# A change to a kernel

A Trainium2 kernel in raw Bass. Each change is traced through the code before it is run; then its result is given, and at the end why.

## The inputs

From the reference program:

~~~python
kernel_name = 'mk_recurrent_d1_jaxref_r8_281d79'
~~~

The reference program's inputs, by name, type and shape:

~~~text
L0_attn_x: float32 [16, 256, 128]
L0_attn_Wq: float32 [128, 128]
L0_attn_Aq: float32 [128, 8]
L0_attn_Bq: float32 [8, 128]
L0_attn_Wk: float32 [128, 128]
L0_attn_Ak: float32 [128, 8]
L0_attn_Bk: float32 [8, 128]
L0_attn_Wv: float32 [128, 128]
L0_attn_Av: float32 [128, 8]
L0_attn_Bv: float32 [8, 128]
L0_attn_Wp: float32 [128, 128]
L0_ffn_W1: float32 [8, 128, 512]
L0_ffn_b1: float32 [8, 512]
L0_ffn_W2: float32 [8, 512, 128]
L0_ffn_b2: float32 [8, 128]
L0_ffn_Wr: float32 [128, 8]
L0_ffn_br: float32 [8]
~~~

## The kernel

This version passes the check below. Parts that the changes do not touch are left out, as marked.

~~~python
from contextlib import ExitStack
import numpy as np
import concourse.bass as bass
import concourse.mybir as mybir
F32 = mybir.dt.float32
BF16 = mybir.dt.bfloat16
I32 = mybir.dt.int32
U32 = mybir.dt.uint32
ALU = mybir.AluOpType
ACT = mybir.ActivationFunctionType
AX = mybir.AxisListType
P = 128
NB, T, D = 16, 256, 128
NT = NB * T // P
H, DH = 16, 8
NP = H // 2
BLK = 64
# ... lines 18 to 20 left out
E, HID = 8, 512
VL = BLK
NC_H = HID // P
W2, NB1, CROW = HID, HID + NC_H * D, HID + NC_H * D + NC_H
WB = CROW + D
SLOT_TILES = (NB * T + E * (P - 1)) // P
SLOT_ROWS = (SLOT_TILES + 3) // 4 * 4
EPS = 1e-5
LN_GROUPS = (slice(0, 4), slice(4, 16), slice(16, NT))
NEG = -1e30
# ... lines 31 to 49 left out
GROUPS = ((0, 1), (2, 3), (4, 5), (6, 7), (8, 9), (10,))
NG = len(GROUPS)
BURSTS = ((0, 1, 2, 3), (4, 5, 6, 7), (8, 9, 10))
NPV = len(BURSTS)
BURST_OF = {u: n for n, units in enumerate(BURSTS) for u in units}
BURST_AT = {2: (0, 0), 4: (0, 1), 0: (1, 2)}
# ... lines 56 to 78 stand in the diff
MOMENTS_FIRST = {(0, u): 13 + u for u in range(3, NU)} | {(1, u): 24 + u for u in range(8)}
# ... lines 80 to 87 stand in the diff
LOAD_AT = {divmod(FIRST_LOAD + c, NG): c for c in range(CHUNKS)}
GATE_AT = {divmod(FIRST_LOAD + 2 + c, NG): c for c in range(CHUNKS)}
PRODUCT_AT = {divmod(i * NG + g + 1, NG): c for (i, g), c in GATE_AT.items()}
GATED_AT = {max(divmod(i * NG + g + 1, NG), (2 * c + 3, 0)): c for (i, g), c in PRODUCT_AT.items() if c < CHUNKS - 1}
POOL_ADDS = 4
STORE_AT = {divmod(i * NG + g + 2, NG): c for (i, g), c in GATED_AT.items()}
def bank_uses():
# ... lines 95 to 110 left out
    for i in range(NB):
        for g, units in enumerate(GROUPS):
            for u in units:
                act.append(("scores", i, u))
# ... lines 115 to 136 left out
            if (i, g) == CROW_AT:
                vec.append(("crow",))
            if (i, g) == CROW_SPREAD_AT:
                vec += [("crow", 0), ("crow", 1)]
# ... lines 141 to 151 left out
def program(nc, x, w_dense, lora, br, b1, w_experts, const_f32, const_bf16, const_rows, zero_rows, out):
    x_tiles = x.rearrange("b (j p) d -> p (b j) d", p=P)
    out_tiles = out.rearrange("b (j p) d -> p (b j) d", p=P)
    xn_dram = nc.dram_tensor("normalised_rows", [NT * P, D], F32).ap()
    xn_tiles = xn_dram.rearrange("(n p) d -> p n d", p=P)
    y_dram = nc.dram_tensor("expert_rows", [(NT + SLOT_ROWS) * P, D], F32).ap()
# ... lines 158 to 160 left out
    with ctx:
        def sb(name, shape, dt=F32):
            return ctx.enter_context(nc.sbuf_tensor(name, shape, dt))
        def sem(name):
# ... lines 165 to 171 stand in the diff
        iota_tile = cf[0:1, 2 * P + 8:2 * P + 8 + SLOT_TILES]
        of_half = cf[:, 2 * P + 50:2 * P + 52]
        iota_slot = cf[:, 2 * P + 8:2 * P + 8 + SLOT_ROWS]
# ... lines 175 to 188 stand in the diff
        wp_sb = dense[:, 3 * P:4 * P]
        wr_sb = dense[:, 4 * P:4 * P + E]
        w_eff = sb("w_eff", [P, 2, P])
        w_v = sb("w_v", [P, 2, BLK])
        hT = sb("hT", [P, 2, NC_H, P])
        lora_sb = hT[0:RANK, :, :, :].rearrange("p r c k -> p (r c k)")[:, 0:7 * P]
# ... lines 195 to 200 left out
        zeros = sb("zeros", [P, D])
        eps = sb("eps", [P, 1])
        x_all = sb("x_all", [P, NT, D])
        xn_all = sb("xn_all", [P, NT, D])
        xnT_all = sb("xnT_all", [P, NB, T])
        s_all = xnT_all[:, :, :].rearrange("p b (j d) -> p (b j) d", d=D)
# ... lines 207 to 214 left out
        r32 = sb("r32", [P, 6, NT])
        r32i = sb("r32i", [P, 2, NT], I32)
        r40 = sb("r40", [P, 2, SLOT_ROWS])
        r8 = sb("r8", [P, 8, E])
        r8i = sb("r8i", [P, 2, E], I32)
        te_cmp = sb("te_cmp", [1, SLOT_TILES, E])
        te_f = sb("te_f", [1, 2, SLOT_TILES])
# ... lines 222 to 234 left out
        o_tok = sb("o_tok", [P, 2, D])
        o2T = sb("o2T", [P, 2 * P])
        w_all = sb("w_all", [P, E, WB])
        w_slots = sb("w_slots", [P, 3, WB])
        w_slot = [w_slots[:, r] for r in range(3)]
        xs_slot = sb("xs_slot", [P, 2, 4, D])
# ... lines 241 to 247 stand in the diff
        rt = xs_slot[:, :, :, :].rearrange("p r j d -> p (r j d)")[:, 0:3 * NT * E].rearrange("p (c n) -> p c n", c=3)
        y_slot = sb("y_slot", [P, 3, D])
        y_tok = xn_all
        gate_e = [w_slot[r][:, 0:CHUNK * D].rearrange("p (j d) -> p j d", d=D) for r in range(2)]
# ... lines 252 to 258 stand in the diff
            gathered0 gathered1 gathered2 gathered3 gathered4 gathered5 gathered6 gathered7 tanh_done gate_done gated_done
            added added_vec last_done stored""".split()
        S = {n: sem(n) for n in names}
        vec_full, vec_empty = ([sem(f"vec_{n}{k}") for k in range(4)] for n in ("full", "empty"))
        act_full, act_empty = ([sem(f"act_{n}{k}") for k in range(3)] for n in ("full", "empty"))
# ... lines 264 to 266 left out
        def lens(unit):
            n, pairs = UNITS[unit]
            return n, pairs, BLK * (n + 1)
        def wait_vec_full(eng, *key):
            k, use = VEC[key]
            eng.wait_ge(vec_full[k], use + 1)
            return vec_bank[k], vec_empty[k]
        def wait_act_full(eng, *key):
            k, use = ACTS[key]
            eng.wait_ge(act_full[k], use + 1)
            return act_bank[k], act_empty[k]
        def wait_vec_emptied(eng, *key):
            k, use = VEC[key]
            eng.wait_ge(vec_empty[k], use + 1)
# ... lines 281 to 291 left out
        def load_const_rows(eng, c, s0, s1):
            for j in range(2):
                eng.dma_start(qk_all[CONST_SLOT + j::ROW_STEP, s0:s1].rearrange("x b p s t -> x b (p s t)"),
                              const_rows[j].unsqueeze(1).to_broadcast([P // ROW_STEP, s1 - s0, 2 * NP * T])).then_inc(S[f"const_rows{c}"], 16)
        block = ctx.enter_context(nc.Block())
        @block.sync
        def _(sp):
# ... lines 299 to 301 left out
            sp.dma_start(cf[:, 0:P], const_f32[:, 0:P]).then_inc(S["ident_in"], 16)
            load_x(1, 4, 8)
            sp.dma_start(cb[:, :], const_bf16).then_inc(S["masks_in"], 16)
            sp.dma_start(cf[:, P:], const_f32[:, P:]).then_inc(S["constants_in"], 16)
            load_x(2, 8, 16)
            def clear_max_rows(b):
                wait_act_emptied(sp, "scores", b - STACKS, NU - 1)
# ... lines 309 to 317 left out
            def keep_rows(c):
# ... lines 319 to 322 left out
                sp.dma_start(xn_tiles[:, 8 * c:8 * (c + 1), :], xn_all[:, 8 * c:8 * (c + 1), :]).then_inc(S["rows_kept"], 16)
# ... lines 324 to 336 left out
            def load_expert(e):
                sp.dma_start(w_all[:, e, 0:NB1], w_experts[e]).then_inc(S["experts_in"], 16)
            def load_y(c):
# ... lines 340 to 342 left out
                tiles = slice(CHUNK * c, CHUNK * (c + 1))
                sp.dma_start(y_tok[:, tiles, :], y_tiles[:, tiles, :]).then_inc(S[f"gathered{c}"], 16)
            def store_out(c):
# ... lines 346 to 349 left out
                tiles = slice(CHUNK * c, CHUNK * (c + 1))
                sp.dma_start(out_tiles[:, tiles, :], y_tok[:, tiles, :]).then_inc(S["stored"], 16)
            for i in range(NB):
                for g in range(NG):
# ... lines 354 to 371 left out
                    if (i, g) in KEEP_ROWS_AT:
                        keep_rows(KEEP_ROWS_AT[i, g])
# ... lines 374 to 377 left out
            for c in range(CHUNKS - 1):
                if c not in STORE_AT.values() or [at for at, n in STORE_AT.items() if n == c][0] >= (NB, 0):
# ... lines 380 to 386 left out
        def _(pool):
            pool.memset(eps[:, :], EPS)
            pool.memset(zeros[:, :], 0.0).then_inc(S["zero_src"], 1)
            for r in range(2):
                pool.memset(v_diag[r][:, :, :, :], 0.0).then_inc(S["vd_zero"], 1)
# ... lines 392 to 394 left out
            def third_part(b):
                r = b % PART_BUFS
                wait(pool, f"q3_out{r}", 16 * COPIES[2] * (b // PART_BUFS))
                pool.wait_ge(S["part2_done"], b + 1)
# ... lines 399 to 407 stand in the diff
                    pool.wait_ge(S["rows_done"], 1)
                    pool.wait_ge(S["rows_kept"], 16 * 4)
                if q >= 2:
                    wait_act_full(pool, "rows", q - 2)
                pool.indirect_dma_start(xs_slot[:, q % 2, t % 4, :], None, xn_dram[:, :],
                                        bass.IndirectOffsetOnAxis(from_row[:, t:t + 1], axis=0)).then_inc(S[f"xs_in{t % 8}"], 16)
            def scatter_y(t):
                wait_vec_emptied(pool, "y", t)
                if t == 0:
                    pool.wait_ge(S["tokens_done"], 1)
                pool.indirect_dma_start(y_dram[:, :], bass.IndirectOffsetOnAxis(token_of[:, t:t + 1], axis=0),
                                        y_slot[:, t % 3, :], None).then_inc(S[f"y_out{t % 3}"], 16)
            def add_x(c):
                pool.wait_ge(S["gated_done"], c + 1)
                tiles = slice(CHUNK * c, CHUNK * (c + 1))
                pool.tensor_tensor(y_tok[:, tiles, :], y_tok[:, tiles, :], x_all[:, tiles, :], ALU.add).then_inc(S["added"], 1)
            pool.wait_ge(S["nmr_done"], 1)
            normalise(3)
            pool.wait_ge(S["vd_zero"], 2)
            pool.wait_ge(S["constants_in"], 16)
            for r in range(2):
                pool.tensor_copy(v_halves[r][:, :, :, DH], of_half.unsqueeze(1).to_broadcast([P, NBLK * NP, 2])).then_inc(S["vd_one"], 1)
# ... lines 430 to 440 left out
                if n >= 16:
                    normalise(n)
            for i in range(NB):
# ... lines 444 to 455 stand in the diff
                            scatter_y(t - 1)
            for c in range(POOL_ADDS):
                add_x(c)
        @block.scalar
        def _(act):
# ... lines 461 to 463 left out
            act.activation(ln[:, 7, 0:1], zeros[:, 0:1], ACT.Sqrt)
            load_const_rows(act, 0, 0, 1)
            def deviation(group):
                g = LN_GROUPS[group]
                act.wait_ge(S["var_done"], group + 1)
                act.activation(ln[:, 4, g], ln[:, 3, g], ACT.Sqrt, bias=eps[:, :], scale=1.0 / D).then_inc(S["std_done"], 1)
# ... lines 470 to 472 left out
            def keep_xT(m):
                b0, b1 = XT[m]
                bank, emptied = wait_act_full(act, "xT", m)
                act.activation(xnT_all[:, b0:b1, :].rearrange("p b t -> p (b t)"), bank[:, 0:(b1 - b0) * T], ACT.Copy).then_inc(emptied, 1)
            def first_part(b):
                r = b % PART_BUFS
                bank, _ = wait_vec_full(act, "qk", b)
                wait(act, f"q1_out{r}", 16 * COPIES[0] * (b // PART_BUFS))
                act.activation(parts[:, r, 0], bank[:, :].rearrange("p (s t) -> p s t", s=2), ACT.Copy).then_inc(S["part1_done"], 1)
            def second_part(b):
# ... lines 483 to 485 left out
                act.activation(parts[:, r, 1], rem[:, b % 2], ACT.Copy).then_inc(S["part2_done"], 1)
            def keep_v(b):
                wait(act, "pv_ps", (b - 1) * NPV)
                bank, emptied = wait_act_full(act, "v", b)
# ... lines 490 to 494 left out
                last.then_inc(emptied, 1)
            def max_rows(b):
                r = b % 2
                wait(act, f"max_in{r}", 16 * (b // 2))
                bank, emptied = wait_act_full(act, "nmax", b)
                act.activation(nmaxT[r][:, :], bank[0:2 * MAX_PARTS * NP, 0:T], ACT.Copy).then_inc(emptied, 1)
            def counts():
                bank, emptied = wait_act_full(act, "counts")
                act.activation(tile_counts[:, :, :], bank[:, 0:2].unsqueeze(2).to_broadcast([P, 2, P]), ACT.Copy).then_inc(emptied, 1)
# ... lines 504 to 516 left out
            act.wait_ge(S["vd_one"], 2)
# ... lines 518 to 534 left out
            def out_o2T(b):
                bank, emptied = wait_act_full(act, "o2T", b)
                if b > 0:
                    wait_act_full(act, "s", b - 1)
                act.activation(o2T[:, :], bank[:, 0:2 * P], ACT.Copy).then_inc(emptied, 1)
            def out_s(b):
                bank, emptied = wait_act_full(act, "s", b)
                act.activation(s_all[:, 2 * b:2 * b + 2, :], bank[:, 0:2 * D].rearrange("p (j d) -> p j d", d=D), ACT.Copy, scale=0.5).then_inc(emptied, 1)
            def gate_tanh(c):
                tiles = slice(CHUNK * c, CHUNK * (c + 1))
                act.wait_ge(S[f"gathered{c}"], 16)
                wait(act, "gate_done", c - 1)
                act.activation(gate_e[c % 2], y_tok[:, tiles, :], ACT.Tanh, scale=0.5).then_inc(S["tanh_done"], 1)
            def turn_rows(q):
                bank, emptied = wait_act_full(act, "rows", q)
                tiles = min(4, SLOT_TILES - 4 * q)
                act.activation(xsT_slot[:, q % 2, 0:tiles, :].rearrange("p j k -> p (j k)"), bank[:, 0:tiles * P], ACT.Copy).then_inc(emptied, 1)
            def copy_weights(t):
                e = act.value_load(tile_expert[0:1, t:t + 1], min_val=0, max_val=E - 1)
# ... lines 554 to 559 stand in the diff
                    wait_vec_full(act, "o_tok", b - 1)
                act.activation(oT[:, :], pv_bank[:, :], ACT.Copy).then_inc(S["oT_done"], 1)
            for i in range(NB):
                for g, units in enumerate(GROUPS):
                    for u in units:
# ... lines 565 to 568 left out
                        bank, emptied = wait_act_full(act, "scores", i, u)
                        act.activation(probs[:, m % PROBS, 0:w], bank[:, 0:w], ACT.Exp).then_inc(emptied, 1)
# ... lines 571 to 582 left out
                        keep_v(i + 1)
                    if i > 0 and g == OUT:
                        out_s(i - 1)
                    if (i, g) == ROWS_PLACE:
# ... lines 587 to 600 stand in the diff
                        if t + 1 < SLOT_TILES:
                            copy_weights(t + 1)
                    if (i, g) in GATE_AT:
                        gate_tanh(GATE_AT[i, g])
# ... lines 605 to 607 left out
        def _(dve):
            seq = [0]
            def then(ins):
                seq[0] += 1
                ins.then_inc(S["dve_seq"], 1)
                dve.wait_ge(S["dve_seq"], seq[0])
# ... lines 614 to 618 left out
            def unit_max(b, u):
                n, pairs, ln_u = lens(u)
                bank, emptied = wait_vec_full(dve, "max", b, u)
                dve.tensor_reduce(row_max[b % 2][:, n, pairs[0]:pairs[-1] + 1],
                                  bank[:, 0:ln_u * len(pairs)].rearrange("p (c k) -> p c k", k=ln_u), AX.X, ALU.max).then_inc(emptied, 1)
            def between(group, k):
                if group == 1 and k in (1, 4, 7):
                    unit_max(0, k // 3)
                if group == 2 and k in (1, 4, 7):
                    unit_max(1, 8 + k // 3)
            def follow(ins, group, k):
                seq[0] += 1
                ins.then_inc(S["dve_seq"], 1)
                between(group, k)
                dve.wait_ge(S["dve_seq"], seq[0])
            def statistics(group):
# ... lines 635 to 640 left out
                dve.scalar_tensor_tensor(ln[:, 3, g], ln[:, 1, g], 0.25 * D, ln[:, 2, g], ALU.mult, ALU.add).then_inc(S["var_done"], 1)
# ... lines 642 to 650 left out
                dve.scalar_tensor_tensor(nmr[:, g], ln[:, 0, g], -0.5, rstd[:, g], ALU.mult, ALU.mult).then_inc(S["nmr_done"], 1)
                dve.wait_ge(S["nmr_done"], group + 1)
            def normalise(n):
                dve.tensor_scalar(xn_all[:, n, :], x_all[:, n, :], rstd[:, n:n + 1], nmr[:, n:n + 1], ALU.mult, ALU.add).then_inc(S["xn_vec"], 1)
            def remainder(b):
                r = b % 2
                bank, emptied = wait_vec_full(dve, "qk", b)
                dve.wait_ge(S["part1_done"], b + 1)
                wait(dve, "part3_done", b - 1)
                dve.tensor_tensor(rem[:, r], bank[:, :].rearrange("p (s t) -> p s t", s=2), parts[:, b % PART_BUFS, 0], ALU.subtract).then_inc(emptied, 1)
# ... lines 661 to 671 left out
            dve.tensor_scalar(w_eff[:, 0, :], w_eff[:, 0, :], float(DH) ** -0.5, None, ALU.mult).then_inc(S["w_eff_done"], 1)
# ... lines 673 to 678 left out
            def max_parts(b, n):
                r = b % 2
                if n == 0:
# ... lines 682 to 686 left out
                    dve.tensor_scalar(nmax[r][:, :, 0, :], row_max[r][:, :, :], -1.0, None, ALU.mult).then_inc(S["nmax1"], 1)
                if n == 1:
                    dve.wait_ge(S["nmax1"], b + 1)
                    dve.scalar_tensor_tensor(nmax_rem[:, :, :], row_max[r][:, :, :], -1.0, nmax[r][:, :, 0, :],
                                             ALU.mult, ALU.subtract).then_inc(S["nmax_r"], 1)
# ... lines 692 to 698 left out
            m3 = [rt[:, c, :].rearrange("p (n e) -> p n e", e=E) for c in range(3)]
            iota3 = iota8.unsqueeze(1).to_broadcast(shape)
            def keep_logits(m):
                b0, b1 = XT[m]
                tiles = slice(2 * b0, 2 * b1)
                bank, emptied = wait_vec_full(dve, "logits", m)
# ... lines 705 to 707 left out
                dve.tensor_tensor(logits[:, tiles, :], bank[:, 0:2 * (b1 - b0) * E].rearrange("p (n e) -> p n e", e=E),
                                  br_sb[:, :].unsqueeze(1).to_broadcast([P, 2 * (b1 - b0), E]), ALU.add).then_inc(emptied, 1)
            def choose():
                for m in range(NX):
                    wait_vec_emptied(dve, "logits", m)
                then(dve.tensor_reduce(r32[:, 0, :], logits[:, :, :], AX.X, ALU.max))
                then(dve.tensor_tensor(m3[0], logits[:, :, :], r32[:, 0, :].unsqueeze(2).to_broadcast(shape), ALU.is_equal))
# ... lines 715 to 728 stand in the diff
                bank, emptied = wait_vec_full(dve, "rank")
                dve.tensor_tensor(m3[1], bank[:, 0:NT * E].rearrange("p (n e) -> p n e", e=E),
# ... lines 731 to 741 stand in the diff
                                       r32[:, 4, :].unsqueeze(2).to_broadcast(hot), ALU.is_equal))
            def tile_numbers():
# ... lines 744 to 753 stand in the diff
                dve.scalar_tensor_tensor(r40[:, 1, :], bank[:, SLOT_ROWS:2 * SLOT_ROWS], float(P), r40[:, 0, :], ALU.mult, ALU.add).then_inc(emptied, 1)
                wait_vec_emptied(dve, "ids")
                dve.tensor_scalar(from_row[:, :], r40[:, 1, :], -1.0, 0.0, ALU.add, ALU.max).then_inc(S["rows_done"], 1)
                then(dve.scalar_tensor_tensor(r40[:, 0, :], r40[:, 1, :], 0.0, spare_ids, ALU.is_equal, ALU.mult))
# ... lines 758 to 766 stand in the diff
                dve.wait_ge(S["b1_in"], 16)
                dve.tensor_scalar(w_all[:, :, NB1:CROW], b1_sb[:, :, :], -1.0, None, ALU.mult).then_inc(S["b1_done"], 1)
                then(dve.tensor_scalar(b1_cols, b1_sb[:, :, :].unsqueeze(3).to_broadcast([P, E, NC_H, E]), 0.0, None, ALU.max))
# ... lines 770 to 772 left out
            for b in range(2):
                for u in range(3, NU) if b == 0 else range(8):
                    unit_max(b, u)
# ... lines 776 to 782 left out
                    if (b, u) == (1, 7):
                        then(last)
# ... lines 785 to 788 left out
            def divide(b, second):
# ... lines 790 to 794 left out
                else:
# ... lines 796 to 798 left out
                    dve.tensor_tensor(o_tok[:, :, :].rearrange("p j (c d) -> p (j c) d", d=DH), ov[:, :, 0:DH],
                                      rz[:, :].unsqueeze(2).to_broadcast([P, 2 * H, DH]), ALU.mult).then_inc(vec_empty[k], 1)
            def relu(t):
# ... lines 802 to 804 left out
                dve.tensor_tensor(hT[:, t % 2], vec_bank[k][:, :].rearrange("p (c k) -> p c k", c=NC_H),
                                  w_slot[t % 3][:, NB1:CROW].unsqueeze(2).to_broadcast([P, NC_H, P]), ALU.max).then_inc(vec_empty[k], 1)
            def keep_y(t):
# ... lines 808 to 820 stand in the diff
                dve.scalar_tensor_tensor(y_tok[:, tiles, :], gate_e[c % 2], 1.0, y_tok[:, tiles, :], ALU.add, ALU.mult).then_inc(S["gate_done"], 1)
            def gated(c, tiles):
                wait_act_emptied(dve, "s", (tiles.stop - 1) // 2)
                dve.wait_ge(S["gate_done"], c + 1)
                dve.tensor_tensor(y_tok[:, tiles, :], y_tok[:, tiles, :], s_all[:, tiles, :], ALU.mult).then_inc(S["gated_done"], 1)
            def add_x(c, tiles):
                dve.wait_ge(S["gated_done"], c + 1)
# ... lines 828 to 834 stand in the diff
                        divide(i - 1, False)
                    if g < 2 and i + 1 < NB:
                        max_parts(i + 1, 2 * g)
# ... lines 838 to 841 left out
                    for m in LOGITS_AT.get((i, g), ()):
                        keep_logits(m)
                    if (i, g) == CHOOSE_AT:
# ... lines 845 to 869 stand in the diff
                        if t < SLOT_TILES:
                            relu(t)
                        if t > 0:
# ... lines 873 to 875 left out
                    if (i, g) in GATED_AT:
                        c = GATED_AT[i, g]
                        gated(c, slice(CHUNK * c, CHUNK * (c + 1)))
                        if c >= POOL_ADDS:
                            add_x(c, slice(CHUNK * c, CHUNK * (c + 1)))
            divide(NB - 1, False)
            divide(NB - 1, True)
            gated(CHUNKS - 1, slice(NT - 4, NT - 2))
            add_x(CHUNKS - 1, slice(NT - 4, NT - 2))
            tiles = slice(NT - 2, NT)
            bank, _ = wait_act_full(dve, "s", NB - 1)
            then(dve.scalar_tensor_tensor(y_tok[:, tiles, :], bank[:, 0:2 * D].rearrange("p (j d) -> p j d", d=D), 0.5,
                                          y_tok[:, tiles, :], ALU.mult, ALU.mult))
            dve.tensor_tensor(y_tok[:, tiles, :], y_tok[:, tiles, :], x_all[:, tiles, :], ALU.add).then_inc(S["last_done"], 1)
        @block.tensor
        def _(pe):
# ... lines 892 to 903 left out
            def warm(count, bank):
                for n in range(count):
                    pe.matmul(bank[:, :], cold[:, 0:P], cold.unsqueeze(1).to_broadcast([P, 2, 2 * D]), start=True, stop=True)
            warm(8, vec_bank[3])
            pe.wait_ge(S["dense_in"], 32)
            for n in range(3):
                last = pe.matmul(pv_bank[:, n * P:(n + 1) * P], lora_b[:, n, :], lora_a[:, n, :], start=(n == 0), stop=True,
                                 skip_group_check=True)
            last.then_inc(S["lora_ps"], 1)
            def normalised(n):
                for sem_name, tiles in (("xn_vec", NORM_VEC), ("xn_act", NORM_ACT), ("xn_pool", NORM_POOL)):
                    if n in tiles:
                        pe.wait_ge(S[sem_name], tiles.index(n) + 1)
# ... lines 917 to 936 left out
            def route(m):
# ... lines 938 to 940 left out
                for n in range(2 * (b1 - b0)):
                    last = pe.matmul(bank[:, n * E:(n + 1) * E], xnT_all[:, b0 + n // 2, n % 2 * P:(n % 2 + 1) * P], wr_sb,
                                     start=(n == 0), stop=True, skip_group_check=True)
                last.then_inc(full, 1)
            def count_tiles():
                pe.wait_ge(S["onehot_done"], 1)
                bank, full = begin_act("counts")
                oh = onehot_b[:, :, :].rearrange("p n e -> p (n e)")
                for h in range(2):
                    last = pe.matmul(bank[:, h:h + 1], oh[:, h * P:(h + 1) * P], one_b, start=(h == 0), stop=True, skip_group_check=True)
                last.then_inc(full, 1)
            def rank():
                wait_act_emptied(pe, "counts")
                bank, full = begin_vec("rank")
                pe.matmul(bank[:, 0:NT * E], before_b, onehot_b[:, :, :].rearrange("p n e -> p (n e)"), start=True, stop=False,
                          skip_group_check=True)
                for h in range(2):
                    for c0, c1 in ((0, NT * E), (NT * E, (NT + 1) * E)):
                        last = pe.matmul(bank[:, c0:c1], tile_counts[:, h, :], later_b[:, h, c0:c1], start=False, stop=(h == 1), skip_group_check=True)
                last.then_inc(full, 1)
            def slot_tokens():
# ... lines 962 to 971 stand in the diff
            def stack_ready(b):
                if b < 3:
                    pe.wait_ge(S[f"const_rows{b}"], 16 * 2)
# ... lines 975 to 978 left out
            def max_pair(b, u, c, bank):
                n, pairs, ln_u = lens(u)
                q, k, p = q_stack[b % STACKS], k_stack[b % STACKS], pairs[c]
                for a in range(2):
                    rows, to = slice(HALF * a, HALF * (a + 1)), slice(HALF * (1 - a), HALF * (2 - a))
                    pe.matmul(bank[to, c * ln_u:(c + 1) * ln_u], q[rows, p, n * BLK:(n + 1) * BLK], k[rows, p, 0:(n + 1) * BLK],
                              start=(c == 0), stop=False, skip_group_check=True)
            def max_mask(u, bank, full):
                n, pairs, ln_u = lens(u)
                for a in range(2):
                    rows, to = slice(HALF * a, HALF * (a + 1)), slice(HALF * (1 - a), HALF * (2 - a))
                    last = pe.matmul(bank[to, 0:ln_u * len(pairs)].rearrange("p (c k) -> p c k", k=ln_u)[:, :, n * BLK:], ident_b[rows, rows],
                                     mask_qk[rows].unsqueeze(1).to_broadcast([HALF, len(pairs), BLK]), start=False, stop=True,
                                     skip_group_check=True)
# ... lines 993 to 1001 left out
            def scores_mask(u, bank, full):
                n, pairs, ln_u = lens(u)
                for a in range(2):
                    rows = slice(HALF * a, HALF * (a + 1))
                    last = pe.matmul(bank[rows, 0:ln_u * len(pairs)].rearrange("p (c k) -> p c k", k=ln_u)[:, :, 0:BLK], ident_b[rows, rows],
                                     mask_kq[rows].unsqueeze(1).to_broadcast([HALF, len(pairs), BLK]), start=False, stop=True,
                                     skip_group_check=True)
# ... lines 1009 to 1016 left out
            def scores(b, u):
# ... lines 1018 to 1032 left out
            def values(b, burst):
# ... lines 1034 to 1037 left out
                for w in BURSTS[burst]:
                    n, pairs, ln_u = lens(w)
                    kb = NBLK - 1 - n
                    wait_act_emptied(pe, "scores", b, w)
                    for c, p in enumerate(pairs):
                        j, half = p % 4, p // 4
                        last = pe.matmul(pv_bank[32 * j:32 * j + 32, half * T + kb * BLK:(half + 1) * T], v_diag[b % 2][:, kb, p, :],
                                         probs[:, (b * NU + w) % PROBS, c * ln_u:(c + 1) * ln_u], start=(kb == 0 and half == 0), stop=(kb == NBLK - 1),
                                         skip_group_check=True)
# ... lines 1047 to 1081 left out
            def hidden(t):
# ... lines 1083 to 1085 left out
                for c in range(NC_H):
                    last = pe.matmul(bank[:, c * P:(c + 1) * P], w_slot[t % 3][:, c * P:(c + 1) * P], xsT_slot[:, t // 4 % 2, t % 4, :],
                                     start=(c == 0), stop=True, skip_group_check=True)
                last.then_inc(full, 1)
            def output(t):
                wait_vec_emptied(pe, "hidden", t)
                bank, full = begin_vec("y", t)
                for c in range(NC_H):
                    last = pe.matmul(bank[:, 0:D], hT[:, t % 2, c, :], w_slot[t % 3][:, W2 + c * D:W2 + (c + 1) * D],
                                     start=(c == 0), stop=(c == NC_H - 1))
                last.then_inc(full, 1)
            def constant_rows():
# ... lines 1098 to 1100 left out
                bank, full = begin_vec("crow")
                for e in range(E):
                    for c in range(NC_H):
                        chunk = NC_H * e + c
                        pe.matmul(bank[32 * c:32 * c + 32, 0:D], b1_flat[:, E * chunk:E * chunk + 32], w_all[:, e, W2 + c * D:W2 + (c + 1) * D],
                                  start=(e == 0), stop=(e == E - 1 and c > 0), skip_group_check=True)
                pe.matmul(bank[0:32, 0:D], ones_f[0:E, 0:32], b2_sb, start=False, stop=True, skip_group_check=True).then_inc(full, 1)
# ... lines 1108 to 1115 stand in the diff
            pe.wait_ge(S["w_eff_done"], 1)
            project(0)
# ... lines 1118 to 1123 stand in the diff
                    max_scores(b, u)
                    if b == 0 and u in PROJECT_FIRST:
                        project(PROJECT_FIRST[u])
                    if (b, u) in TURN_FIRST:
                        turn(TURN_FIRST[b, u])
                    if (b, u) in LOGITS_FIRST:
# ... lines 1130 to 1135 stand in the diff
                        scores(i, u)
                    if g in BURST_AT:
                        steps_ago, burst = BURST_AT[g]
                        if i >= steps_ago:
                            values(i - steps_ago, burst)
                    for m in XT_AT.get((i, g), ()):
                        turn(m)
                    for m in LOGITS_AT.get((i, g), ()):
# ... lines 1144 to 1156 left out
                    if (i, g) == COUNT_AT:
                        count_tiles()
                    if (i, g) == RANK_AT:
                        rank()
                    if (i, g) == IDS_AT:
                        slot_tokens()
                    if (i, g) == CROW_AT:
                        constant_rows()
                    if (i, g) == CROW_SPREAD_AT:
# ... lines 1166 to 1178 left out
def shape_constants():
    def bf16_bits(a):
        u = np.asarray(a, np.float32).view(np.uint32)
# ... lines 1182 to 1188 stand in the diff
    f[:, 2 * P + 8:2 * P + 8 + SLOT_ROWS] = np.arange(SLOT_ROWS)
    f[:, 2 * P + 52] = np.arange(P) + 1
    f[0:BLK, 2 * P + 50] = 1
# ... lines 1192 to 1205 stand in the diff
    rise = rise.reshape(2, NP * T)
    cut, rest = [], rise
    for _ in range(3):
        cut.append(value(bf16_bits(rest)))
        rest = rest - cut[-1].astype(np.float64)
    q, k = np.zeros((2, 2, DH, NP * T)), np.zeros((2, 2, DH, NP * T))
# ... lines 1212 to 1215 left out
    rows = np.stack([a.reshape(2, 2 * DH, NP, T) for a in (q, k)], axis=3).reshape(2, 2 * DH, 2 * NP * T)
    return f, bf16_bits(b), bf16_bits(rows)
def kernel(L0_attn_x, L0_attn_Wq, L0_attn_Aq, L0_attn_Bq, L0_attn_Wk, L0_attn_Ak, L0_attn_Bk, L0_attn_Wv, L0_attn_Av,
# ... lines 1219 to 1221 left out
    def pair_order(w):
        w = np.asarray(w)
        return w.reshape(w.shape[0], NP, 2, DH).transpose(0, 2, 3, 1).reshape(w.shape[0], H * DH)
    def halves(w):
        w = np.asarray(w)
        return w.reshape(w.shape[0], NP, 2, DH).transpose(0, 2, 1, 3).reshape(w.shape[0], H * DH)
    w1, w2, b1 = (np.asarray(a) for a in (L0_ffn_W1, L0_ffn_W2, L0_ffn_b1))
    w_experts = np.concatenate([w1, w2.reshape(E, NC_H, P, D).transpose(0, 2, 1, 3).reshape(E, P, NC_H * D)], axis=2)
# ... lines 1230 to 1247 left out
~~~

## The check

Each version is built for the chip and then run in the instruction-level simulator with its race detector on. The run must end, and the outputs must be finite and agree with the reference within bounds. A version can fail by a data race, a semaphore race, a deadlock, NaN or inf, wrong values, a read of memory that it has not written, or a refusal by the build. The simulator fills memory that was never written with NaN and refuses most reads of bytes that still belong to an earlier tile.

## Change 1, to the kernel above

~~~diff
--- before.py
+++ after.py
@@ -56,23 +56,27 @@
 PROBS = 8
 AHEAD = 4
 TURN_O, PROJECT, TURN_MAX, TURN_BACK, VALUES_OF, OUT = 1, 1, 2, 3, 3, 4
-ROWS_TURN = 2 * NG + 4
-TILE_OFFSETS = (1, 2, 4, 5)
+ROWS_TURN = 3 * NG
+TILE_OFFSETS = (2, 3, 5, 6)
 TURNS = [ROWS_TURN + t // 4 * NG + TILE_OFFSETS[t % 4] for t in range(SLOT_TILES + 1)]
 PLACES = [divmod(g, NG) for g in TURNS]
 TILES_AT = {place: (t,) for t, place in enumerate(PLACES)}
 QUADS = (SLOT_TILES + 3) // 4
 ROWS_PLACE = divmod(ROWS_TURN, NG)
 TURN_AT = {PLACES[4 * q - 2]: q for q in range(1, QUADS)} | {ROWS_PLACE: 0}
-FETCH_AT = {divmod(ROWS_TURN - 3 + n, NG): (2 * n, 2 * n + 1) for n in range(4)}
+FETCH_AT = {divmod(ROWS_TURN - 2 + n, NG): (2 * n, 2 * n + 1) for n in range(4)}
 FETCH_AT |= {divmod(TURNS[t - 8] + (1 if TURNS[t - 8] % NG == 0 else 0), NG): (t,) for t in range(8, SLOT_TILES)}
 EXPERT_AT = {(0, g): g for g in range(NG)} | {(1, 1): 6, (1, 2): 7}
-KEEP_ROWS_AT = {(0, 2): 0, (0, 3): 1, (0, 4): 2, (0, 5): 3}
+KEEP_ROWS_AT = {(0, 1): 0, (0, 2): 1, (0, 4): 2, (1, 2): 3}
 K_ON_ACT = 2
-CROW_AT = (2, 2)
-CROW_SPREAD_AT = (2, 3)
-XT_AT = {(0, 1): (5, 6), (0, 2): (7, 8)}
-LOGITS_AT = {(0, g + 1): ms for (_, g), ms in XT_AT.items()}
+CROW_AT = (2, 1)
+CROW_SPREAD_AT = (2, 2)
+XT_AT = {(0, g): (g + 3,) for g in range(2, 6)}
+LOGITS_AT = {divmod(g + 1, NG): ms for (_, g), ms in XT_AT.items()}
+CHOOSE_AT, COUNT_AT, RANK_AT, SLOTS_AT = (1, 0), (1, 1), (1, 2), (1, 3)
+TILE_HOT_AT, TILE_NUMBERS_AT = (1, 4), (1, 5)
+ROW_HOT_AT = {(1, 4): 0, (1, 5): 1, (2, 0): 2, (2, 1): 3}
+IDS_AT, TILE_EXPERTS_AT = (2, 3), (2, 4)
 PROJECT_FIRST = {6: 2, 8: 3}
 TURN_FIRST = {(0, 4): 2, (0, 7): 3, (0, 9): 4}
 LOGITS_FIRST = {(0, 3): 0, (0, 5): 1, (0, 7): 2, (0, 9): 3, (1, 0): 4}
@@ -80,8 +84,6 @@
 MAX_FIRST = (1, 2)
 CHOOSE_AT, COUNT_AT, RANK_AT = (0, 4), (0, 5), (1, 0)
 HOT_AT = {(1, 1): "high", (1, 2): 0, (1, 3): 1, (1, 4): "ids"}
-HOT_VEC, HOT_POOL = (0, 1), (2, 3)
-IDS_AT = (1, 5)
 CHUNK = 4
 CHUNKS = NT // CHUNK
 FIRST_LOAD = TURNS[-1] + 2
@@ -165,7 +167,7 @@
             return ctx.enter_context(nc.semaphore(name))
         banks = [ctx.enter_context(nc.psum_tensor(f"bank{i}", [P, 512], F32)) for i in range(8)]
         vec_bank, act_bank, pv_bank = banks[0:4], banks[4:7], banks[7]
-        cf = sb("cf", [P, 3 * P + 64 + NT + SLOT_ROWS + E])
+        cf = sb("cf", [P, 2 * P + 64 + NT + SLOT_ROWS + E])
         ident_f = cf[:, 0:P]
         ones_f = cf[:, P:2 * P]
         iota8 = cf[:, 2 * P:2 * P + 8]
@@ -175,14 +177,14 @@
         place1 = cf[:, 2 * P + 52:2 * P + 53]
         tile_ids = cf[:, 2 * P + 64:2 * P + 64 + NT]
         spare_ids = cf[:, 2 * P + 64 + NT:2 * P + 64 + NT + SLOT_ROWS]
-        iota_row = cf[:, 2 * P + 64 + NT + SLOT_ROWS:3 * P + 64 + NT + SLOT_ROWS]
-        own_row = cf[:, 3 * P + 64 + NT + SLOT_ROWS:]
-        cb = sb("cb", [P, 2 * BLK + 2 * P + 2 * (NT + 1) * E + 2], BF16)
+        own_row = cf[:, 2 * P + 64 + NT + SLOT_ROWS:]
+        cb = sb("cb", [P, 2 * BLK + 3 * P + 2 * (NT + 1) * E + 2], BF16)
         mask_qk = cb[:, 0:BLK]
         mask_kq = cb[:, BLK:2 * BLK]
         ident_b = cb[:, 2 * BLK:2 * BLK + P]
         before_b = cb[:, 2 * BLK + P:2 * BLK + 2 * P]
         later_b = cb[:, 2 * BLK + 2 * P:2 * BLK + 2 * P + 2 * (NT + 1) * E].rearrange("p (h c) -> p h c", h=2)
+        iota_row = cb[:, 2 * BLK + 2 * P + 2 * (NT + 1) * E + 2:]
         one_b = cb[:, 2 * BLK + 2 * P + 2 * (NT + 1) * E:2 * BLK + 2 * P + 2 * (NT + 1) * E + 1]
         dense = sb("dense", [P, 4 * P + E])
         w_raw = dense[:, 0:3 * P].rearrange("p (n d) -> p n d", n=3)
@@ -241,7 +243,7 @@
         from_row = sb("from_row", [P, SLOT_ROWS], U32)
         token_of = sb("token_of", [P, SLOT_ROWS], U32)
         xsT_slot = sb("xsT_slot", [P, 2, 4, P])
-        crow_diag = hT[:, :, :, :].rearrange("p r c k -> p (r c k)").rearrange("p (e d) -> p e d", e=E)
+        crow_sb = sb("crow_sb", [P, D])
         w_flat = w_slots[:, :, :].rearrange("p r f -> p (r f)")
         row_hot = w_flat[:, 0:NT * P // 2].bitcast(BF16).rearrange("p (n m) -> p n m", m=P)
         tile_hot = w_flat[:, NT * P // 2:NT * P // 2 + NT * SLOT_ROWS].bitcast(BF16).rearrange("p (n c h) -> p n c h", c=2, h=SLOT_ROWS)
@@ -252,7 +254,7 @@
         names = """x_in0 x_in1 x_in2 x_in3 x_in4 dense_in ident_in constants_in masks_in br_in b1_in b1_pad zero_src lora_ps w_eff_done experts_in
             var_done std_done nmr_done dve_seq xn_vec xn_pool xn_act lg_done part1_done part2_done part3_done
             q1_out0 q1_out1 q1_out2 q1_out3 q2_out0 q2_out1 q2_out2 q2_out3 q3_out0 q3_out1 q3_out2 q3_out3 nmax_zero max_zeroed0 max_zeroed1
-            const_rows0 const_rows1 const_rows2 vd_zero vd_one onehot_done slots_done tile_hot_done row_hot_vec row_hot_pool rows_done tokens_done rows_kept tile_expert_done
+            const_rows0 const_rows1 const_rows2 vd_zero vd_one onehot_done slots_done tile_hot_done row_hot_done rows_done tokens_done rows_kept tile_expert_done
             max_in0 max_in1 nmax1 nmax_r nmax2 nmax3
             v_half_done pv_ps oT_done rz_done b1_done b1_cols_done crow_diag_done
             w_done xs_in0 xs_in1 xs_in2 xs_in3 xs_in4 xs_in5 xs_in6 xs_in7 y_out0 y_out1 y_out2
@@ -399,9 +401,6 @@
                 pool.tensor_tensor(parts[:, r, 2], rem[:, b % 2], parts[:, r, 1], ALU.subtract).then_inc(S["part3_done"], 1)
             def normalise(n):
                 pool.tensor_scalar(xn_all[:, n, :], x_all[:, n, :], rstd[:, n:n + 1], nmr[:, n:n + 1], ALU.mult, ALU.add).then_inc(S["xn_pool"], 1)
-            def row_onehot(c):
-                for n in range(8 * c, 8 * (c + 1)):
-                    pool.tensor_scalar(row_hot[:, n, :], iota_row, r32[:, 5, n:n + 1], None, ALU.is_equal).then_inc(S["row_hot_pool"], 1)
             def fetch_rows(t):
                 q = t // 4
                 if t == 0:
@@ -444,12 +443,8 @@
                 for g, units in enumerate(GROUPS):
                     if g == PROJECT + 1 and i + AHEAD < NB:
                         third_part(i + AHEAD)
-                    if (i, g) == (1, 1):
-                        pool.wait_ge(S["slots_done"], 1)
-                        for c in HOT_POOL:
-                            row_onehot(c)
                     for t in FETCH_AT.get((i, g), ()):
-                        wait_act_full(pool, "scores", i, units[t % 2 if t < 8 else 0])
+                        wait_act_full(pool, "scores", i, units[-(t % 2) if t < 8 else 0])
                         fetch_rows(t)
                     for t in TILES_AT.get((i, g), ()):
                         if t > 0:
@@ -554,6 +549,12 @@
                 if t >= 3:
                     wait_vec_emptied(act, "y", t - 3)
                 act.activation(w_slot[t % 3], w_all[:, bass.ds(e, 1), :].rearrange("p o f -> p (o f)"), ACT.Copy).then_inc(S["w_done"], 1)
+            def keep_crow():
+                bank, emptied = wait_vec_full(act, "crow")
+                act.activation(crow_sb[:, :], bank[:, 0:D], ACT.Copy).then_inc(emptied, 1)
+            def spread_crow(h):
+                bank, emptied = wait_vec_full(act, "crow", h)
+                act.activation(w_all[:, 4 * h:4 * h + 4, CROW:WB], bank[:, :].rearrange("p (e d) -> p e d", d=D), ACT.Copy).then_inc(emptied, 1)
             def keep_o(b):
                 act.wait_ge(S["pv_ps"], (b + 1) * NPV)
                 if b > 0:
@@ -587,14 +588,17 @@
                         act.wait_ge(S["tile_expert_done"], 1)
                         act.wait_ge(S["b1_done"], 1)
                         act.wait_ge(S["experts_in"], 16 * E)
-                        for h in range(2):
-                            wait_vec_emptied(act, "crow", h)
                         wait_vec_full(act, "ids")
                         copy_weights(0)
                     for m in XT_AT.get((i, g), ()):
                         keep_xT(m)
                     if (i, g) == COUNT_AT:
                         counts()
+                    if (i, g) == CROW_AT:
+                        keep_crow()
+                    if (i, g) == CROW_SPREAD_AT:
+                        spread_crow(0)
+                        spread_crow(1)
                     if (i, g) in TURN_AT:
                         turn_rows(TURN_AT[i, g])
                     for t in TILES_AT.get((i, g), ()):
@@ -715,14 +719,21 @@
                 then(dve.tensor_tensor(m3[0], m3[0], iota3, ALU.mult))
                 then(dve.tensor_reduce(r32[:, 1, :], m3[0], AX.X, ALU.min))
                 dve.tensor_tensor(onehot_b[:, :, :], iota3, r32[:, 1, :].unsqueeze(2).to_broadcast(shape), ALU.is_equal).then_inc(S["onehot_done"], 1)
+            def maxima_between(i, g, k):
+                if k < len(GROUPS[g]):
+                    unit_max(i + 2, GROUPS[g][k])
+            def chained(ins, at, k):
+                seq[0] += 1
+                ins.then_inc(S["dve_seq"], 1)
+                maxima_between(*at, k)
+                dve.wait_ge(S["dve_seq"], seq[0])
             def segments():
                 bank, _ = wait_vec_full(dve, "rank")
                 dve.memset(r32[:, 2, :], 0.0)
-                then(dve.tensor_scalar(r8[:, 0, :], bank[:, NT * E:(NT + 1) * E], float(P - 1), None, ALU.add))
-                then(dve.tensor_copy(r8i[:, 0, :], r8[:, 0, :]))
-                then(dve.tensor_scalar(r8i[:, 1, :], r8i[:, 0, :], P.bit_length() - 1, None, ALU.arith_shift_right))
+                then(dve.tensor_scalar(r8i[:, 0, :], bank[:, NT * E:(NT + 1) * E], float(P - 1), None, ALU.add))
+                chained(dve.tensor_scalar(r8i[:, 1, :], r8i[:, 0, :], P.bit_length() - 1, None, ALU.arith_shift_right), RANK_AT, 0)
                 then(dve.tensor_copy(r8[:, 1, :], r8i[:, 1, :]))
-                then(dve.tensor_tensor_scan(r8[:, 2, :], r8[:, 1, :], r32[:, 2, 0:E], 0.0, ALU.add, ALU.add))
+                chained(dve.tensor_tensor_scan(r8[:, 2, :], r8[:, 1, :], r32[:, 2, 0:E], 0.0, ALU.add, ALU.add), RANK_AT, 1)
                 then(dve.tensor_tensor(r8[:, 3, :], r8[:, 2, :], r8[:, 1, :], ALU.subtract))
                 then(dve.tensor_scalar(r8[:, 4, :], r8[:, 3, :], float(P), None, ALU.mult))
             def token_slots():
@@ -731,11 +742,12 @@
                                   r8[:, 4, :].unsqueeze(1).to_broadcast(shape), ALU.add).then_inc(emptied, 1)
                 wait_vec_emptied(dve, "rank")
                 then(dve.tensor_tensor(m3[2], m3[1], onehot_b[:, :, :], ALU.mult))
-                then(dve.tensor_reduce(r32[:, 3, :], m3[2], AX.X, ALU.add))
+                chained(dve.tensor_reduce(r32[:, 3, :], m3[2], AX.X, ALU.add), SLOTS_AT, 0)
                 then(dve.tensor_copy(r32i[:, 0, :], r32[:, 3, :]))
-                then(dve.tensor_scalar(r32i[:, 1, :], r32i[:, 0, :], P.bit_length() - 1, None, ALU.arith_shift_right))
+                chained(dve.tensor_scalar(r32i[:, 1, :], r32i[:, 0, :], P.bit_length() - 1, None, ALU.arith_shift_right), SLOTS_AT, 1)
                 then(dve.tensor_copy(r32[:, 4, :], r32i[:, 1, :]))
                 dve.scalar_tensor_tensor(r32[:, 5, :], r32[:, 4, :], -float(P), r32[:, 3, :], ALU.mult, ALU.add).then_inc(S["slots_done"], 1)
+                dve.wait_ge(S["slots_done"], 1)
             def tile_onehot():
                 hot = [P, NT, SLOT_ROWS]
                 then(dve.tensor_tensor(tile_hot[:, :, 0, :], iota_slot.unsqueeze(1).to_broadcast(hot),
@@ -744,10 +756,9 @@
                 then(dve.tensor_tensor(tile_hot[:, :, 1, :], tile_hot[:, :, 0, :], tile_ids.unsqueeze(2).to_broadcast([P, NT, SLOT_ROWS]), ALU.mult))
                 dve.tensor_scalar(tile_hot[:, :, 0, :], tile_hot[:, :, 0, :], place1, None, ALU.mult).then_inc(S["tile_hot_done"], 1)
             def row_onehot(c):
-                dve.wait_ge(S["slots_done"], 1)
-                tiles = slice(8 * c, 8 * (c + 1))
-                dve.tensor_tensor(row_hot[:, tiles, :], iota_row.unsqueeze(1).to_broadcast([P, 8, P]),
-                                  r32[:, 5, tiles].unsqueeze(2).to_broadcast([P, 8, P]), ALU.is_equal).then_inc(S["row_hot_vec"], 1)
+                for n in range(8 * c, 8 * (c + 1)):
+                    last = dve.tensor_scalar(row_hot[:, n, :], iota_row, r32[:, 5, n:n + 1], None, ALU.is_equal)
+                last.then_inc(S["row_hot_done"], 1)
             def keep_ids():
                 bank, emptied = wait_vec_full(dve, "ids")
                 then(dve.tensor_copy(r40[:, 0, :], bank[:, 0:SLOT_ROWS]))
@@ -758,9 +769,9 @@
                 dve.scalar_tensor_tensor(token_of[:, :], r40[:, 1, :], -1.0, r40[:, 0, :], ALU.add, ALU.add).then_inc(S["tokens_done"], 1)
             def tile_experts():
                 te_shape = [1, SLOT_TILES, E]
-                then(dve.tensor_tensor(te_cmp[:, :, :], iota_tile.unsqueeze(2).to_broadcast(te_shape),
-                                       r8[0:1, 2, :].unsqueeze(1).to_broadcast(te_shape), ALU.is_ge))
-                then(dve.tensor_reduce(te_f[:, 0, :], te_cmp[:, :, :], AX.X, ALU.add))
+                chained(dve.tensor_tensor(te_cmp[:, :, :], iota_tile.unsqueeze(2).to_broadcast(te_shape),
+                                          r8[0:1, 2, :].unsqueeze(1).to_broadcast(te_shape), ALU.is_ge), TILE_EXPERTS_AT, 0)
+                chained(dve.tensor_reduce(te_f[:, 0, :], te_cmp[:, :, :], AX.X, ALU.add), TILE_EXPERTS_AT, 1)
                 then(dve.tensor_scalar(te_f[:, 1, :], te_f[:, 0, :], float(E - 1), None, ALU.min))
                 dve.tensor_copy(tile_expert[:, :], te_f[:, 1, :]).then_inc(S["tile_expert_done"], 1)
             def bias_columns():
@@ -808,13 +819,6 @@
                 bank, emptied = wait_vec_full(dve, "y", t)
                 wait(dve, f"y_out{t % 3}", 16 * (t // 3))
                 dve.tensor_tensor(y_slot[:, t % 3, :], bank[:, 0:D], w_slot[t % 3][:, CROW:WB], ALU.add).then_inc(emptied, 1)
-            def crow_to_diag():
-                bank, emptied = wait_vec_full(dve, "crow")
-                dve.tensor_tensor(crow_diag, bank[:, 0:D].unsqueeze(1).to_broadcast([P, E, D]),
-                                  own_row.unsqueeze(2).to_broadcast([P, E, D]), ALU.mult).then_inc(emptied, 1)
-            def crow_keep(h):
-                bank, emptied = wait_vec_full(dve, "crow", h)
-                dve.tensor_copy(w_all[:, 4 * h:4 * h + 4, CROW:WB], bank[:, :].rearrange("p (e d) -> p e d", d=D)).then_inc(emptied, 1)
             def gate_product(c):
                 tiles = slice(CHUNK * c, CHUNK * (c + 1))
                 dve.wait_ge(S["tanh_done"], c + 1)
@@ -828,7 +832,7 @@
                 dve.tensor_tensor(y_tok[:, tiles, :], y_tok[:, tiles, :], x_all[:, tiles, :], ALU.add).then_inc(S["added_vec"], 1)
             for i in range(NB):
                 for g, units in enumerate(GROUPS):
-                    if i + 2 < NB:
+                    if i + 2 < NB and (i, g) not in (RANK_AT, SLOTS_AT, TILE_EXPERTS_AT):
                         for u in units:
                             unit_max(i + 2, u)
                     if g == TURN_O and i > 0:
@@ -845,25 +849,20 @@
                         choose()
                     if (i, g) == RANK_AT:
                         segments()
+                    if (i, g) == SLOTS_AT:
                         token_slots()
                     if (i, g) == (0, 2):
                         bias_columns()
-                    if (i, g) in HOT_AT:
-                        if HOT_AT[i, g] == "high":
-                            tile_onehot()
-                        elif HOT_AT[i, g] == "ids":
-                            tile_numbers()
-                        else:
-                            row_onehot(HOT_AT[i, g])
+                    if (i, g) == TILE_HOT_AT:
+                        tile_onehot()
+                    if (i, g) == TILE_NUMBERS_AT:
+                        tile_numbers()
+                    if (i, g) in ROW_HOT_AT:
+                        row_onehot(ROW_HOT_AT[i, g])
                     if (i, g) == IDS_AT:
                         keep_ids()
-                    if (i, g) == (2, 0):
+                    if (i, g) == TILE_EXPERTS_AT:
                         tile_experts()
-                    if (i, g) == CROW_AT:
-                        crow_to_diag()
-                    if (i, g) == CROW_SPREAD_AT:
-                        crow_keep(0)
-                        crow_keep(1)
                     if g == PROJECT and i + AHEAD < NB:
                         remainder(i + AHEAD)
                     for t in TILES_AT.get((i, g), ()):
@@ -962,10 +961,8 @@
                 pe.wait_ge(S["tile_hot_done"], 1)
                 bank, full = begin_vec("ids")
                 for n in range(NT):
-                    if n // 8 in HOT_VEC:
-                        pe.wait_ge(S["row_hot_vec"], n // 8 + 1)
-                    else:
-                        pe.wait_ge(S["row_hot_pool"], n + 1 - 8 * len(HOT_VEC))
+                    if n % 8 == 0:
+                        pe.wait_ge(S["row_hot_done"], n // 8 + 1)
                     last = pe.matmul(bank[:, 0:2 * SLOT_ROWS], row_hot[:, n, :], tile_hot[:, n].rearrange("p c h -> p (c h)"),
                                      start=(n == 0), stop=(n == NT - 1))
                 last.then_inc(full, 1)
@@ -1108,8 +1105,10 @@
             def spread_rows(h):
                 wait_vec_emptied(pe, "crow")
                 bank, full = begin_vec("crow", h)
-                pe.matmul(bank[:, :], ones_f, crow_diag[:, 4 * h:4 * h + 4, :].rearrange("p e d -> p (e d)"),
-                          start=True, stop=True).then_inc(full, 1)
+                for e in range(4):
+                    last = pe.matmul(bank[:, e * D:(e + 1) * D], own_row[:, 4 * h + e:4 * h + e + 1].to_broadcast([P, P]), crow_sb[:, :],
+                                     start=(e == 0), stop=True, skip_group_check=True)
+                last.then_inc(full, 1)
             warm(7, vec_bank[3])
             pe.wait_ge(S["ident_in"], 16)
             turn(0)
@@ -1118,6 +1117,7 @@
             turn(1)
             project(1)
             project_v(0)
+            warm(12, pv_bank)
             pe.wait_ge(S["masks_in"], 16)
             for b in range(2):
                 for u in range(NU):
@@ -1130,6 +1130,8 @@
                         route(LOGITS_FIRST[b, u])
                     if (b, u) == MAX_FIRST:
                         turn_max(0)
+                    warm(1, pv_bank)
+            warm(4, pv_bank)
             for i in range(NB):
                 for g, units in enumerate(GROUPS):
                     for u in units:
@@ -1182,7 +1184,7 @@
         return ((u + 0x7fff + ((u >> 16) & 1)) >> 16).astype(np.uint16)
     def value(bits):
         return (bits.astype(np.uint32) << 16).view(np.float32)
-    f = np.zeros((P, 3 * P + 64 + NT + SLOT_ROWS + E), np.float32)
+    f = np.zeros((P, 2 * P + 64 + NT + SLOT_ROWS + E), np.float32)
     f[:, 0:P] = np.eye(P)
     f[:, P:2 * P] = 1.0
     f[:, 2 * P:2 * P + E] = np.arange(E) - E
@@ -1192,14 +1194,13 @@
     f[BLK:, 2 * P + 51] = 1
     f[:, 2 * P + 64:2 * P + 64 + NT] = np.arange(NT)
     f[:, 2 * P + 64 + NT:2 * P + 64 + NT + SLOT_ROWS] = NT * P + 1 + np.arange(P * SLOT_ROWS).reshape(P, SLOT_ROWS)
-    f[:, 2 * P + 64 + NT + SLOT_ROWS:3 * P + 64 + NT + SLOT_ROWS] = np.arange(P)
-    f[:, 3 * P + 64 + NT + SLOT_ROWS:] = np.arange(P)[:, None] % 32 == np.arange(E)
+    f[:, 2 * P + 64 + NT + SLOT_ROWS:] = np.arange(P)[:, None] % 32 == np.arange(E)
     i, j = np.arange(P)[:, None] % BLK, np.arange(BLK)[None, :]
     n, m = np.arange(P)[:, None], np.arange(P)[None, :]
     rows, columns = np.arange(NT * E)[:, None], np.arange((NT + 1) * E)[None, :]
     later = (rows % E == columns % E) & (rows // E < columns // E)
     later = later.reshape(2, P, (NT + 1) * E).transpose(1, 0, 2).reshape(P, 2 * (NT + 1) * E)
-    b = np.concatenate([np.where(j > i, NEG, 0), np.where(j < i, NEG, 0), n == m, n < m, later, np.ones((P, 2))], axis=1)
+    b = np.concatenate([np.where(j > i, NEG, 0), np.where(j < i, NEG, 0), n == m, n < m, later, np.ones((P, 2)), 0 * n + m], axis=1)
     start = 2.0 ** (-2.0 ** (-(np.log2(H) - 3)))
     slope = np.array([start * start ** h for h in range(H)], np.float32).astype(np.float64)
     rise = slope.reshape(NP, 2).T[:, :, None] * np.arange(T)
~~~

### Trace

1. Hunks in order.
- Constants: ROWS_TURN 16 to 18, TILE_OFFSETS, FETCH_AT, KEEP_ROWS_AT, CROW_AT (2,1), CROW_SPREAD_AT (2,2), XT_AT, LOGITS_AT. New assignments are those of CHOOSE_AT, COUNT_AT, RANK_AT, SLOTS_AT, TILE_HOT_AT, TILE_NUMBERS_AT, ROW_HOT_AT, IDS_AT, TILE_EXPERTS_AT.
- Next hunk: HOT_VEC, HOT_POOL and the old IDS_AT go; neighbouring lines are context.
- `cf` shrinks by P columns; `iota_row` moves into `cb` as bf16; `own_row` moves.
- `crow_diag` (view of hT) becomes `crow_sb` [P, D].
- Semaphores row_hot_vec and row_hot_pool become row_hot_done.
- Pool: `row_onehot` and its slots_done wait go; the fetch wait uses `units[-(t % 2)]`.
- ACT: `keep_crow`, `spread_crow`; the "crow" emptied waits before `copy_weights(0)` go.
- DVE: `chained` with maxima between; `r8i` written directly; a slots_done wait; row one-hots by `tensor_scalar`; crow functions removed; a new schedule.
- PE: row_hot_done waits, `spread_rows` with four matmuls, extra `warm` calls.
- Host: constant arrays match the new layout.

2. Which values do the schedule names hold after the module runs? The first hunk adds `CHOOSE_AT, COUNT_AT, RANK_AT, SLOTS_AT = (1, 0), (1, 1), (1, 2), (1, 3)`. The second hunk prints, as unchanged context after `MAX_FIRST = (1, 2)`, the line `CHOOSE_AT, COUNT_AT, RANK_AT = (0, 4), (0, 5), (1, 0)`. Its header says 8 old lines and 6 new; the printed lines are six context and two removed, so the context line really stays. It runs later and wins: CHOOSE_AT = (0,4), COUNT_AT = (0,5), RANK_AT = (1,0). SLOTS_AT stays (1,3). `HOT_AT` is also left over but the printed DVE loop no longer uses it.

3. The new logits schedule. `XT_AT = {(0, g): (g + 3,) for g in range(2, 6)}` gives (0,2):5, (0,3):6, (0,4):7, (0,5):8. `LOGITS_AT` uses divmod(g+1, 6): (0,3):5, (0,4):6, (0,5):7, (1,0):8. LOGITS_FIRST covers 0 to 4, so there are nine groups. The before version had 5 and 6 at (0,2), 7 and 8 at (0,3), all ahead of (0,4).

4. Does DVE finish group 8 before `choose()`? In its loop at (0,4) it runs `for m in LOGITS_AT.get((i, g), ()): keep_logits(m)`, which is m = 6, then `if (i, g) == CHOOSE_AT`, which calls `choose()`. That function starts with `for m in range(NX): wait_vec_emptied(dve, "logits", m)`. The definition of NX is left out, but `keep_logits` indexes `XT[m]` for m up to 8 and `choose` reads all of `logits`, so NX covers 0 to 8.

5. Can another engine supply the increments? `wait_vec_emptied` is `eng.wait_ge(vec_empty[k], use + 1)`. For "logits" 7 the release is the `.then_inc(emptied, 1)` of `keep_logits(7)` on DVE, which stands at (0,5) in program order, behind the wait. For "logits" 8 it stands at (1,0). Could vec_empty[k] reach use + 1 by releases of later uses of bank k? A later use must be filled by PE, and the logits bank must be emptied first; the body of `begin_vec` is left out, but the counting wait on `use + 1` only makes sense with that rule. Even without it, most later vector-bank releases (max, rank, hidden) are also DVE instructions behind the stuck one. The Trainium skill's PSUM page describes the VectorE queue as strict FIFO, so `keep_logits(7)` cannot overtake. DVE therefore blocks for ever at (0,4).

6. Does the rest stop as well? PE `count_tiles()` at (0,5) waits `onehot_done` >= 1, set only at the end of `choose()`. PE stops there, and ACT `counts()` waits on PE. Everything downstream starves. This happens on every schedule, and before any output is stored.

7. Remaining places. Constants: `cb` width is 128 + 384 + 528 + 2 = 1042; the host concatenation gives 64 + 64 + 128 + 128 + 528 + 2 + 128 = 1042. `iota_row` starts at 128 + 256 + 528 + 2 = 914 and holds 128 columns, values 0 to 127, exact in bf16. The layout closes.

8. Space: `cf` loses 512 B per partition, `cb` gains 256 B, `crow_sb` adds 512 B; net growth is 256 B, small.

9. Is `crow_sb` written before read? ACT `keep_crow` waits on "crow" full, then writes and increments emptied; `spread_rows` waits with `wait_vec_emptied(pe, "crow")`. All 128 partitions are covered by the four 32-row blocks of `constant_rows`. The dropped "crow" waits on ACT concern writes that ACT itself makes to `w_all` at (2,2), read by `copy_weights(0)` at (3,0). A same-engine read-after-write still wants a semaphore by the skill's ScalarE and VectorE material, but `wait_vec_full(act, "ids")` follows, and "ids" is begun at (2,3) after the crow uses. Whether it shares their bank lies in left-out lines, so this point stays open and would come later than step 5.

10. `warm(12, pv_bank)` overwrites pv_bank, where the LoRA products lay. PE has waited `w_eff_done`, and `project_v(0)` comes before; its body is in left-out lines. Not decided, but no deadlock stems from it.

11. Row one-hots: `row_onehot` issues eight writes and increments on the last. DVE's FIFO order and `row_hot_done` >= n // 8 + 1 cover PE's reads. The scalar `r32[:, 5, n:n + 1]` is ready through `dve.wait_ge(S["slots_done"], 1)` in `token_slots`, at (1,3) before (1,4). `maxima_between` at RANK_AT = (1,0) takes units 0 and 1, both skipped by the loop condition there, so no maximum is lost.

12. Weighing: the leftover assignment in step 2 makes `choose()` run at (0,4) ahead of its own logits 7 and 8. That wait can never be met and is certain. The open items in steps 9 and 10 would matter at best as possible races, one of them in program part never reached. The forecast is a hang, on DVE's wait for "logits" 7.

Verdict before the run: it deadlocks (chance of passing: 3 in 100).

### Result

The version deadlocked.

~~~text
DeadlockException: Deadlock detected!
simulate(): machine quiescent with 7 timeline(s) still parked — deadlock:
  Core 0: DVE waits for an instruction of its own.
  Core 0: DVE is stuck at I-2783 (EventSemaphore, just before kernel.py:717): vec_empty1 (Sem200) is 11 and must be >= 12. DVE I-2796 (TensorTensor, kernel.py:712) would add 1, but comes 7 instructions after this wait, on the same engine; 63 more instructions would add to it.
  Core 0: PE is stuck at I-4516 (EventSemaphore, just before kernel.py:949): onehot_done (Sem147) is 0 and must be >= 1. DVE I-2792 (TensorTensor, kernel.py:721) would add 1, but comes 5 instructions after I-2783, where DVE is stuck.
  Core 0: PL is stuck at I-502 (TensorTensor, kernel.py:401): part2_done (Sem125) is 5 and must be >= 6. ACT I-1027 (Activation, kernel.py:481) would add 1, but comes 17 instructions after I-1001, where ACT is stuck; 10 more instructions would add to it.
  Core 0: SP is stuck at I-165 (DMACopy, kernel.py:319): act_empty1 (Sem207) is 8 and must be >= 11. ACT I-1004 (Activation, kernel.py:571) would add 1, but comes 2 instructions after I-1001, where ACT is stuck; 77 more instructions would add to it.
  Core 0: ACT is stuck at I-1001 (Activation, kernel.py:498): act_full0 (Sem203) is 8 and must be >= 9. PE I-4518 (Matmult, kernel.py:949) would add 1, but comes 2 instructions after I-4516, where PE is stuck; 78 more instructions would add to it.
~~~

## Trying a fix

Step 2 names the fault: the leftover assignment puts `choose()` at (0, 4). The message matches step 5: DVE's I-2783 needs `vec_empty1` at 12, it is 11, and DVE's own I-2796, the release in `keep_logits`, follows. The repair must let the new places stand.

~~~diff
--- before.py
+++ after.py
@@ -83,5 +83,4 @@
 MOMENTS_FIRST = {(0, u): 13 + u for u in range(3, NU)} | {(1, u): 24 + u for u in range(8)}
 MAX_FIRST = (1, 2)
-CHOOSE_AT, COUNT_AT, RANK_AT = (0, 4), (0, 5), (1, 0)
 HOT_AT = {(1, 1): "high", (1, 2): 0, (1, 3): 1, (1, 4): "ids"}
 CHUNK = 4
~~~

At (1, 0) DVE now runs `keep_logits(8)` before `choose()`, so each release counted stands ahead of its wait. Counting at (1, 1), rank at (1, 2), slots at (1, 3) and one-hots from (1, 4) follow in order, and maxima skipped at `RANK_AT` are taken in `segments`. The risk is code that the hang kept from running: the order of vector banks in left-out `bank_uses` lines, and the `crow` rows written and read on ACT. These probably hold. Chance of passing: 86 in 100.

The patched version passed the check.

The run confirms that removing the surviving assignment is enough in the simulator; the patched version was not run on a chip. It cures the fault by giving the new places effect, and gives up no part of the change. The doubts about the `bank_uses` order and the `crow` rows rested partly on left-out lines, and the check found nothing there. `HOT_AT` remains as a leftover that the printed loop no longer uses.

## Why change 1 failed

The rule comes from the code: a wait can never be met when every increment that could still meet it stands behind it on its own in-order queue, or depends on something that does. The Trainium skill's PSUM page calls the VectorE queue strict FIFO, so a chip would hang too (not run). Before the change, logits groups 5 and 6 were kept at (0,2) and groups 7 and 8 at (0,3), all ahead of `choose()` at (0,4).

The trace in hindsight. The forecast was right. Step 2 with steps 4 and 5 decided it, and the message bears out step 6's PE and ACT stops. Step 12 holds too: of its two open items, the one never reached is step 9's, at (2,2). The `warm(12, pv_bank)` of step 10 stands before the main loop, and PE had passed it when it stopped in `count_tiles()`. Step 10 and the bank doubt of step 9 rested on left-out lines. The patched version keeps both accesses and passed the simulator, which found no race there; that says nothing of a chip.

To carry over. When a diff re-times a schedule through module-level names, check that no older assignment of the same name remains further down, then compare the effective place of each consumer with the new places of its producers, on the same engine and on any engine that in turn waits for it.
